# A change to a kernel

A Trainium2 kernel in raw Bass for eight cores. Each change is traced through the code before it is run; then its result is given, and at the end why.

## The inputs

From the reference program:

~~~python
kernel_name = 'mk_xattn_ffn_d2_seqx_r4_23f0f0'
~~~

The reference program's inputs, by name, type and shape, before any split over the cores:

~~~text
x: float32 [2, 1024, 256]
ctx_1024: float32 [2, 64, 256]
L0_xattn_Wq: float32 [256, 512]
L0_xattn_Wk: float32 [256, 512]
L0_xattn_Wv: float32 [256, 512]
L0_xattn_Wo: float32 [512, 256]
L0_xattn_bo: float32 [256]
L0_ffn_W1: float32 [8, 1024, 256]
L0_ffn_b1: float32 [8, 1024]
L0_ffn_W2: float32 [8, 256, 1024]
L0_ffn_b2: float32 [8, 256]
L1_xattn_Wq: float32 [256, 256]
L1_xattn_Wk: float32 [256, 256]
L1_xattn_Wv: float32 [256, 256]
L1_xattn_Wo: float32 [256, 256]
L1_ffn_gamma_x: float32 [256]
L1_ffn_gamma_slot: float32 [256]
L1_ffn_slot_embeds: float32 [8, 128, 256]
L1_ffn_w1: float32 [256, 1024]
L1_ffn_w2: float32 [1024, 256]
~~~

## The kernel

This version passes the check below. Parts that the changes do not touch are left out, as marked.

~~~python
import numpy as np
import concourse.bass as bass
from concourse import mybir
from contextlib import ExitStack
F32 = mybir.dt.float32
F32R = mybir.dt.float32r
ALU = mybir.AluOpType
ACT = mybir.ActivationFunctionType
AXX = mybir.AxisListType.X
CORES = 8
P = 128
BATCH, TOKENS, D = 2, 1024, 256
TILES = TOKENS // P
GROUPS = CORES // BATCH
GT = TOKENS // GROUPS
KT = D // P
KEYS = 64
H0, DH0 = 8, 64
WK = KEYS // GROUPS
H1, DH1 = 16, 16
PAIRS = H1 // 2
PC = 2 * DH1
INTER = 1024
OC = INTER // P
SLOTS = 1024
SM = SLOTS // P
CS = 2 * P
CHUNKS = SLOTS // CS
# ... lines 29 to 70 stand in the diff
PAIR_USERS = [(s[0][0], s[1]) for s in STEPS if s[0] == "T" or s[0] == "L" and s[1] != 3 or s[0] == "L_part" and s[2] == 0]
PAIR_OF = {u: ((n + 1) % 3) for n, u in enumerate(PAIR_USERS)}
PAIR_BEFORE = {u: PAIR_USERS[n - 3] if n >= 3 else None for n, u in enumerate(PAIR_USERS)}
PAIR_BANK = (2, 4, 6)
assert [PAIR_OF[u] for u in (("L", 0), ("L", 1), ("L", 2), ("L", 7), ("T", 6), ("T", 7))] == [1, 2, 0, 1, 2, 0]
PACK = {"ident": P, "ctx": KT * P, "pe": KT * KEYS, "mask_k": P, "mask_v": PC, "gx": KT, "gs": KT, "b1": GROUPS * OC}
def build(nc, x, packed, wq0T, wk0, wv0, wo0, bo, fw, fb2, wkv1T, wqo1T, slot, w1, w2, out):
    es = ExitStack()
    with es:
        base = 1152
        KB = 1024
        def place(name, cols, kb, dt=F32):
            return nc.alloc_sbuf_tensor_at(name, [P, cols], dt, offset=base + int(kb * KB))
        def sem(name):
            return es.enter_context(nc.semaphore(name))
# ... lines 86 to 94 left out
        xTD_hi = place("xTD_hi", KT * TOKENS, 45, F32R)
        xTD_lo = place("xTD_lo", KT * TOKENS, 53, F32R)
        a_hi = place("a_hi", GROUPS * KT * P, 61, F32R)
        a_lo = place("a_lo", GROUPS * KT * P, 65, F32R)
# ... lines 99 to 110 stand in the diff
        pT_hi = place("pT_hi", 2 * P, 210, F32R)
        pT_lo = place("pT_lo", 2 * P, 211, F32R)
        wqo_hi = place("wqo_hi", 2 * KT * D, 109, F32R)
        wqo_lo = place("wqo_lo", 2 * KT * D, 113, F32R)
        wqo_f = place("wqo_f", 2 * KT * D, 113)
        vc = place("vc", PAIRS * PC, 161)
        sig = [place(f"sig{i}", 2 * GT, 163 + 2 * i) for i in range(4)]
        q_hi = [place(f"q_hi{i}", KT * GT, kb, F32R) for i, kb in enumerate((191, 171))]
# ... lines 119 to 122 left out
        for ch, kb in zip("ABCD", (205, 207, 212, 205)):
            lnx[ch] = place(f"ln{ch}", 2 * D, kb)
        for ch, kb in zip("ABC", (175, 214, 218)):
# ... lines 126 to 132 left out
        kT0 = place("kT0", 4 * KEYS, 49)
        vB = place("vB", 2 * 4 * KEYS, 50)
        kc_hi = place("kc_hi", KT * P, 141, F32R)
        kc_lo = place("kc_lo", KT * P, 142, F32R)
        kc_f = place("kc_f", KT * P, 142)
        hcT = place("hcT", KT * KEYS, 139)
        bo_s = place("bo_s", D, 140)
        sq = place("sq", SM * D, 153)
        slot_s = place("slot_s", SM * D, 183)
        own_l = place("own_l", SM * GT, 214)
        top = place("top", GT, 163)
        diag = place("diag", GT, 164)
        part_sum = place("part_sum", 4 * GT, 166)
        e2T_hi = place("e2T_hi", SM * GT, 61, F32R)
        e2T_lo = place("e2T_lo", SM * GT, 69, F32R)
# ... lines 148 to 164 left out
        packs = {}
# ... lines 166 to 169 left out
        ident, ctx_s = packs["ident"], packs["ctx"]
        sc = {}
# ... lines 172 to 180 left out
        bank = [psum[:, i * 512:(i + 1) * 512] for i in range(8)]
        a_bank = (2, 3, 4, 6)
        vw_bank = (7, 6)
        y_bank = (bank[1], bank[3])
        def pair(u):
            b = 0 if u == ("L", 3) else PAIR_BANK[PAIR_OF[u]]
            return psum[:, b * 512:(b + 2) * 512]
# ... lines 188 to 194 stand in the diff
             "consts", "ones_done", "hc_ready", "k0_psum", "v0_psum", "kT0_done", "vB_done", "bo_done", "a_psum", "a_hi_done",
             "a_lo_done", "vw_psum", "vwf_done", "vw_hi_done", "vw_lo_done", "l1_psum", "kc_made", "kc_hi_done",
             "kc_lo_done", "vc_made", "wqo_hi_done", "wqo_lo_done"))
        slot_sq, slot_rs, slot_ready, gg_ready, se_psum, se_hid, se_lod = (sem(n) for n in (
            "slot_sq", "slot_rs", "slot_ready", "gg_ready", "se_psum", "se_hi_done", "se_lo_done"))
        w1_hid, w1_lod, w2_hid, w2_lod, warmed = (sem(n) for n in ("w1_hi_done", "w1_lo_done", "w2_hi_done", "w2_lo_done", "warmed"))
        xT_psum, xT_hid, xT_lod = sem("xT_psum"), sem("xT_hi_done"), sem("xT_lo_done")
        bn_done, st_ready, fl_done, ve_ready, rs_ready, ln_ready = {}, {}, sem("fl_done"), {}, {}, {}
        for ch in "ABCD":
            bn_done[ch] = sem(f"bn_done{ch}")
            st_ready[ch] = sem(f"st_ready{ch}")
            ve_ready[ch] = sem(f"ve_ready{ch}")
            rs_ready[ch] = sem(f"rs_ready{ch}")
# ... lines 208 to 217 stand in the diff
            "l_own", "top_done", "top_psum", "top_neg", "diag_done", "spread_psum", "own_shift", "own_exp", "sum_step", "sum_psum"))
        (l_psum, l_max, l_exp, l_rec, l_norm, t_psum, t_hid, t_lod, sl_psum, slT_hid, slT_lod) = (sem(n) for n in (
            "l_psum", "l_max", "l_exp", "l_rec", "l_norm", "t_psum", "t_hi_done", "t_lo_done",
            "sl_psum", "slT_hi_done", "slT_lo_done"))
        (h_psum, g_act, g_hi, g_lo, p_part, pr_hid, pr_lod, e2_hid, e2_lod, y_psum, y_rec, y_ready) = (sem(n) for n in (
# ... lines 223 to 226 left out
        def f(ap):
            return ap.bitcast(F32)
# ... lines 229 to 235 left out
            tiles = (xTD_hi, xTD_lo) if ch == "D" else (xT_hi[ch], xT_lo[ch])
            s = slice(g * GT, (g + 1) * GT) if ch == "D" else slice(0, GT)
            return [t[:, :].rearrange("p (k n) -> p k n", k=KT)[:, :, s] for t in tiles]
        def xT_bank(ch, g):
            return bank[XT_TURN[ch, g] % 2]
        def quarters(t, q):
            return t[:, q * 512:(q + 1) * 512]
        def wait_pair(eng, u):
# ... lines 244 to 246 left out
            if was[0] == "L":
                eng.wait_ge(l_own, was[1] + 1)
            else:
                eng.wait_ge(t_lod, was[1] + 1)
        block = es.enter_context(nc.Block())
        @block.sync
# ... lines 253 to 262 stand in the diff
                sp.dma_start(pack[:, :], packed).then_inc(in_pack, 16)
            def load_q0():
                sp.dma_start(wq0s[:, :], wq0T).then_inc(in_q0, 16)
            def load_b2():
                sp.wait_ge(consts, 3)
                sp.dma_start(z0[0:1, :], fb2).then_inc(in_b2, 16)
            def load_kv1():
                sp.dma_start(wkv1s[:, :], wkv1T).then_inc(in_kv1, 16)
            def load_qo():
                sp.dma_start(wqo_f[:, :], wqo1T).then_inc(in_qo, 16)
            def load_slot():
                sp.dma_start(slot_s[:, :], slot).then_inc(in_slot, 16)
            steps = {"ld_pack": load_pack, "ld_q0": load_q0, "ld_x": load_x, "ld_w": load_w, "ld_b2": load_b2, "ld_kv1": load_kv1, "ld_qo": load_qo, "ld_slot": load_slot}
            for name, *which in STEPS:
                if name in steps:
# ... lines 278 to 284 stand in the diff
            sp.dma_start(w1_f[:, :], w1).then_inc(in_ew1, 16)
            ov = out.rearrange("(t p) d -> t p d", p=P)
            for u in range(2):
                sp.wait_ge(y_ready, u + 1)
                sp.dma_start(ov[u, :, :], y[u][:, :]).then_inc(out_done, 16)
            sp.wait_ge(out_done, 32)
        @block.gpsimd
        def _(pool):
            g_ = nc.gpsimd
            g_.memset(ones[:, :], 1.0).then_inc(consts, 1)
# ... lines 295 to 333 stand in the diff
                pool.wait_ge(slot_rs, 1)
                g_.tensor_tensor(sc["rss"], sc["ss"], sc["mhalf"], ALU.pow).then_inc(slot_rs, 1)
                pool.wait_ge(slot_rs, 2)
                g_.tensor_scalar(sc["rss"], sc["rss"], float(D) ** 0.5, None, ALU.mult).then_inc(slot_rs, 1)
                pool.wait_ge(slot_rs, 3)
                for i in range(2):
                    rows = slot_s[:, i * (4 * D):(i + 1) * (4 * D)].rearrange("p (m n) -> p m n", m=4)
                    g_.tensor_tensor(rows, rows, sc["rss"][:, 4 * i:4 * i + 4].unsqueeze(2).to_broadcast([P, 4, D]), ALU.mult).then_inc(slot_ready, 1)
            def normed(ch, g):
                pool.wait_ge(xn_hid, g + 1)
                part = slice(g * 2 * D, (g + 1) * 2 * D)
                g_.tensor_tensor(xn_lo[:, part], lnx["D"][:, :], f(xn_hi[:, part]), ALU.subtract).then_inc(xn_lod, 1)
            def heads_v():
                pool.wait_ge(vw_hid, 1)
                g_.tensor_tensor(vw_lo[:, :], vw_f[:, :], f(vw_hi[:, :]), ALU.subtract).then_inc(vw_lod, 1)
            def wqo():
                pool.wait_ge(wqo_hid, 1)
                g_.tensor_tensor(wqo_lo[:, :], wqo_f[:, :], f(wqo_hi[:, :]), ALU.subtract).then_inc(wqo_lod, 1)
            def w2_(i):
                pool.wait_ge(w2_hid, i + 1)
                g_.tensor_tensor(quarters(w2_lo, i), quarters(w2_f, i), f(quarters(w2_hi, i)), ALU.subtract).then_inc(w2_lod, 1)
            def own_sum():
                pool.wait_ge(own_exp, 2)
                g_.tensor_tensor(part_sum[:, :], own_l[:, 0:4 * GT], own_l[:, 4 * GT:8 * GT], ALU.add).then_inc(sum_step, 1)
                pool.wait_ge(sum_step, 1)
# ... lines 359 to 365 stand in the diff
        @block.scalar
        def _(act):
            a_ = nc.scalar
            for dst, src, there in ((wk0s, wk0, in_k0), (wv0s, wv0, in_v0), (wo0s, wo0, in_o0)):
                act.dma_start(dst[:, :], src).then_inc(there, 16)
            act.dma_start(bo_s[:, :], bo.to_broadcast([P, D])).then_inc(in_bo, 16)
            def copy(dst, src, done):
                a_.activation(dst, src, ACT.Copy).then_inc(done, 1)
# ... lines 374 to 379 stand in the diff
            def keys():
                act.wait_ge(consts, 1)
                copy(ones_r[:, :], ones[:, :], ones_done)
                act.wait_ge(k0_psum, 1)
                copy(kT0[:, :], bank[0][:, 0:4 * KEYS], kT0_done)
            def heads_k():
# ... lines 386 to 390 left out
            def heads_v():
                act.wait_ge(vwf_done, 2)
                copy(vw_hi[:, :], vw_f[:, :], vw_hid)
            def softmax(g):
                act.wait_ge(e_in, g + 1)
                a_.activation(probs[:, :], probs[:, :], ACT.Exp, scale=DH0 ** -0.5).then_inc(e_out, 1)
            def probsT(g):
                act.wait_ge(pT_psum, g + 1)
                if g >= 1:
                    act.wait_ge(a_out, g)
                copy(pT_hi[:, :], bank[3][:, 0:2 * P], pT_hid)
            def l1_keys():
                act.wait_ge(kc_made, 1)
                copy(kc_hi[:, :], kc_f[:, :], kc_hid)
            def wqo():
                act.wait_ge(in_qo, 16)
                copy(wqo_hi[:, :], wqo_f[:, :], wqo_hid)
            def csplit(g):
                act.wait_ge(w_used, 4 * g + 4)
# ... lines 410 to 420 stand in the diff
                    last = a_.activation(sq[:, m * D:(m + 1) * D], slot_s[:, m * D:(m + 1) * D], ACT.Square, accum_out=sc["ss"][:, m:m + 1])
                last.then_inc(slot_sq, 1)
            def se(q):
                act.wait_ge(gg_ready, 1)
                act.wait_ge(se_psum, q + 1)
                a_.activation(quarters(se_hi, q), bank[7], ACT.Copy, scale=sc["gg"][:, q // 2:q // 2 + 1]).then_inc(se_hid, 1)
            def query(g):
# ... lines 428 to 430 left out
                copy(q_hi[g % 2][:, :], bank[2], q_hid)
            def sig_(g, j):
# ... lines 433 to 436 left out
                a_.activation(sig[j][:, :], bank[6 + j % 2], ACT.Sigmoid, scale=DH1 ** -0.5).then_inc(s_sig, 1)
            def val(g, ct):
                act.wait_ge(o_part, 2 * g + 2)
                copy(o_hi[:, :], bank[3], o_hid)
            def normed(ch, g):
                act.wait_ge(ln_ready["D"], 2 * g + 2)
                copy(xn_hi[:, g * 2 * D:(g + 1) * 2 * D], lnx["D"][:, :], xn_hid)
            def logits(m):
# ... lines 445 to 447 left out
                a_.activation(ef[m % 3][:, :], pair(("L", m)), ACT.Exp, bias=sc["ncol"][:, m:m + 1],
                              accum_out=sc["zcol"][:, m:m + 1]).then_inc(l_exp, 1)
# ... lines 450 to 464 left out
            def w2_(i):
                act.wait_ge(in_ew2, 16)
                copy(quarters(w2_hi, i), quarters(w2_f, i), w2_hid)
            def hidden(c, j):
# ... lines 469 to 472 left out
                a_.activation(hf[j % 2][:, :], bank[4 + j % 2], ACT.Gelu).then_inc(g_act, 1)
            def expert(c, j):
                if j == 3:
                    act.wait_ge(p_part, 4 * c + 4)
                    copy(quarters(pr_hi, c), bank[0], pr_hid)
            def spread(i):
                act.wait_ge(own_shift, i + 1)
                half = own_l[:, i * 4 * GT:(i + 1) * 4 * GT]
                a_.activation(half, half, ACT.Exp).then_inc(own_exp, 1)
            def own_split(i):
                act.wait_ge(own_exp, i + 1)
# ... lines 484 to 490 stand in the diff
                if name in steps:
                    steps[name](*which)
                if (name, *which) == ("softmax", GROUPS - 1):
                    a_.activation(sc["warm"][:, 0:1], ones[:, 0:1], ACT.Sigmoid).then_inc(warmed, 1)
                if (name, *which) == ("S_out", 2):
                    a_.activation(sc["warm"][:, 1:2], ones[:, 0:1], ACT.Gelu).then_inc(warmed, 1)
        @block.vector
        def _(dve):
            v_ = nc.vector
            def low(dst, src, hi, done):
                v_.tensor_tensor(dst, src, f(hi), ALU.subtract).then_inc(done, 1)
            def stats(ch, g):
# ... lines 503 to 510 left out
            def aggr(ch, g):
# ... lines 512 to 520 left out
                v_.tensor_scalar(sc["floor"], var, LN_EPS, NORM_EPS ** 2 / D, ALU.add, ALU.mult).then_inc(fl_done, 1)
                dve.wait_ge(fl_done, g + 1)
                v_.tensor_tensor(sc["veD"], sc["floor"], var, ALU.max).then_inc(ve_ready["D"], 1)
            def normed(ch, g):
# ... lines 525 to 527 left out
                if g >= 1:
                    dve.wait_ge(xT_psum, XT_TURN[ch, g - 1] + 1)
                for u in range(2):
                    v_.tensor_scalar(lnx[ch][:, u * D:(u + 1) * D], xs[:, (2 * g + u) * D:(2 * g + u + 1) * D],
                                     sc["mv" + ch][:, 2 * u:2 * u + 1], sc["rs" + ch][:, u:u + 1],
# ... lines 533 to 538 stand in the diff
                v_.tensor_tensor(xg(g), xg(g), bank[b], ALU.add).then_inc(x_ready[ch], 1)
            def keys():
# ... lines 541 to 546 stand in the diff
                for par in range(2):
                    rows = slice(DH0 * par, DH0 * (par + 1))
                    v_.tensor_copy(vB[rows, :].rearrange("p (n r j) -> p n r j", r=2, j=WK)[:, :, par, :],
                                   bank[1][rows, 0:4 * KEYS].rearrange("p (n j) -> p n j", j=WK)).then_inc(vB_done, 1)
            def heads_k():
                for i in range(4):
# ... lines 553 to 555 left out
                    v_.tensor_tensor(view(a_lo), bank[a_bank[i]][:, 0:4 * KEYS].rearrange("p (h g j) -> p h g j", h=4, g=GROUPS),
                                     f(view(a_hi)), ALU.subtract).then_inc(a_lod, 1)
                dve.wait_ge(in_bo, 16)
                v_.tensor_scalar(bo_s[:, :], bo_s[:, :], 1.0 / H0, None, ALU.mult).then_inc(bo_done, 1)
            def heads_v():
# ... lines 561 to 568 left out
            def scores_max(g):
# ... lines 570 to 573 left out
            def scores(g):
# ... lines 575 to 578 left out
            def softmax_sum(g):
# ... lines 580 to 583 left out
            def softmax_rec(g):
# ... lines 585 to 588 left out
            def softmax(g):
                dve.wait_ge(rc_done, g + 1)
                v_.tensor_tensor(pv, pv, wide(sc["rc"]), ALU.mult).then_inc(p_ready, 1)
            def probsT(g):
                dve.wait_ge(pT_hid, g + 1)
                low(pT_lo[:, :], bank[3][:, 0:2 * P], pT_hi[:, :], pT_lod)
            def attend(g):
                dve.wait_ge(a_out, g + 1)
                residual("B", g, 6)
            def l1_keys():
# ... lines 599 to 605 left out
            def l1_values():
# ... lines 607 to 609 left out
            def csplit(g):
                dve.wait_ge(c_hid, g + 1)
                low(c_lo[g % 2][:, :], bank[5], c_hi[g % 2][:, :], c_lod)
            def ffn(g):
                dve.wait_ge(b_out, g + 1)
                residual("C", g, 4)
            def se_scale():
                v_.tensor_tensor(sc["gg"], packs["gx"], packs["gs"], ALU.mult).then_inc(gg_ready, 1)
            def se(q):
# ... lines 619 to 621 left out
            def query(g):
                dve.wait_ge(q_hid, g + 1)
                low(q_lo[g % 2][:, :], bank[2], q_hi[g % 2][:, :], q_lod)
            def val(g, ct):
                dve.wait_ge(o_hid, g + 1)
                low(o_lo[:, :], bank[3], o_hi[:, :], o_lod)
            def proj(g):
# ... lines 629 to 646 left out
            def hidden(c, j):
# ... lines 648 to 654 left out
            def expert(c, j):
# ... lines 656 to 658 left out
            def own_top():
                dve.wait_ge(l_own, SM)
                v_.tensor_reduce(top[:, :], own_l[:, :].rearrange("p (m n) -> p n m", m=SM), AXX, ALU.max).then_inc(top_done, 1)
            def own_topT():
# ... lines 663 to 665 left out
                for u in range(2):
                    v_.tensor_scalar(diag[:, u * P:(u + 1) * P], ident, sc["nrow"][:, u:u + 1], None, ALU.mult).then_inc(diag_done, 1)
            def spread(i):
                dve.wait_ge(spread_psum, 1)
                half = own_l[:, i * 4 * GT:(i + 1) * 4 * GT].rearrange("p (m n) -> p m n", m=4)
                v_.tensor_tensor(half, half, bank[7][:, 0:GT].unsqueeze(1).to_broadcast([P, 4, GT]), ALU.add).then_inc(own_shift, 1)
            def own_split(i):
                dve.wait_ge(e2_hid, i + 1)
                half = slice(i * 4 * GT, (i + 1) * 4 * GT)
                low(e2T_lo[:, half], own_l[:, half], e2T_hi[:, half], e2_lod)
            def own_sumT():
                dve.wait_ge(sum_psum, 1)
                v_.reciprocal(sc["rrow"], bank[6][:, 0:2]).then_inc(y_rec, 1)
            def finish():
                dve.wait_ge(y_rec, 1)
                for u in range(2):
# ... lines 682 to 688 stand in the diff
                     "own_sumT_out": own_sumT, "finish": finish}
            for name, *which in STEPS:
                if name in steps:
                    steps[name](*which)
        @block.tensor
        def _(pe_):
# ... lines 695 to 700 stand in the diff
                elif n == 1:
                    pe_.wait_ge(vB_done, 2)
                if n == 0:
                    pe_.wait_ge(kT0_done, 1)
                for k in range(KT):
                    for u in range(2):
# ... lines 707 to 712 stand in the diff
            def project_ctx(b, w, done):
                for ct in range(4):
                    for k in range(KT):
                        last = mm(bank[b][:, ct * KEYS:(ct + 1) * KEYS], w[:, k * 512 + ct * P:k * 512 + (ct + 1) * P],
                                  hcT[:, k * KEYS:(k + 1) * KEYS], start=k == 0, stop=k == KT - 1, skip_group_check=True)
                last.then_inc(done, 1)
            def warm():
                pe_.wait_ge(consts, 1)
                for _ in range(WARM_UP):
                    mm(bank[7][:, 0:P], ones[:, :], ones[:, :], start=True, stop=True, skip_group_check=True)
            def keys():
# ... lines 724 to 726 left out
            def values():
                pe_.wait_ge(in_v0, 16)
                project_ctx(1, wv0s, v0_psum)
            def heads_k():
                pe_.wait_ge(in_q0, 16)
                pe_.wait_ge(kT0_done, 1)
                for k in range(KT):
                    for h in range(H0):
                        par, i = h % 2, h // 2
                        rows = slice(DH0 * par, DH0 * (par + 1))
# ... lines 737 to 739 left out
            def heads_v():
                pe_.wait_ge(vB_done, 2)
                pe_.wait_ge(in_o0, 16)
                for g in range(GROUPS):
                    if g == 2:
                        pe_.wait_ge(a_lod, 4)
                    for ct in range(4):
                        rows, b = slice(PC * ct, PC * (ct + 1)), (ct * GROUPS + g) * 2 * WK
# ... lines 748 to 751 left out
            def l1_keys():
# ... lines 753 to 759 left out
            def l1_values():
                pe_.wait_ge(kc_made, 1)
                for k in range(KT):
                    last = mm(bank[7][:, 0:D], ctx_s[:, k * P:(k + 1) * P], wkv1s[:, (2 * k + 1) * D:(2 * k + 2) * D], start=k == 0, stop=k == KT - 1,
                              skip_group_check=True)
                last.then_inc(l1_psum, 1)
            def se(q):
# ... lines 767 to 776 left out
            def scores(g):
# ... lines 778 to 787 left out
            def probsT(g):
                pe_.wait_ge(p_ready, g + 1)
                if g >= 1:
                    pe_.wait_ge(pT_lod, g)
                for u in range(2):
                    last = nc.tensor.transpose(bank[3][:, u * P:(u + 1) * P], probs[:, u * P:(u + 1) * P], ident)
                last.then_inc(pT_psum, 1)
            def attend(g):
                pe_.wait_ge(pT_lod, g + 1)
                if g == 0:
                    pe_.wait_ge(vw_lod, 1)
                else:
                    pe_.wait_ge(x_ready["B"], g)
                for u in range(2):
# ... lines 802 to 820 stand in the diff
                else:
                    pe_.wait_ge(x_ready["C"], g)
                for u in range(2):
                    o = bank[4][:, u * D:(u + 1) * D]
                    for k in range(KT):
                        split3(o, tokens("B", k, u), both(c_hi[g % 2], c_lo[g % 2], k * D, D), k == 0, False)
                    mm(o, ones_r[:, :], z_lo[g % 2][:, :], start=False, stop=False, skip_group_check=True)
                    last = mm(o, ones_r[:, :], z_hi[g % 2][:, :], start=False, stop=True, skip_group_check=True)
                last.then_inc(b_out, 1)
            def query(g):
                pe_.wait_ge(xT_lod, XT_TURN["C", g] + 1)
                if g == 0:
                    pe_.wait_ge(wqo_lod, 1)
                    pe_.wait_ge(e_in, GROUPS)
# ... lines 835 to 841 left out
            def sig_(g, half):
# ... lines 843 to 849 left out
                for ct in range(KT):
                    for n, (keys, q) in enumerate(((kc_hi, q_lo), (kc_lo, q_hi), (kc_hi, q_hi))):
                        for i in range(2):
                            rows = slice(PC * (2 * half + i), PC * (2 * half + i + 1))
# ... lines 854 to 857 left out
            def val(g, ct):
# ... lines 859 to 870 left out
            def proj(g):
# ... lines 872 to 882 left out
            def L_part(m, g):
# ... lines 884 to 899 left out
            def L(m):
# ... lines 901 to 910 left out
                    last = nc.tensor.transpose(pair(("T", m))[:, t * P:(t + 1) * P], ef[m % 3][:, t * P:(t + 1) * P], ident)
# ... lines 912 to 924 left out
            def hidden(c, j):
# ... lines 926 to 938 left out
            def expert(c, j):
# ... lines 940 to 950 left out
            def own_topT():
# ... lines 952 to 956 left out
            def spread():
                pe_.wait_ge(diag_done, 2)
                mm(bank[7][:, 0:GT], ones[:, :], diag[:, :], start=True, stop=True, skip_group_check=True).then_inc(spread_psum, 1)
            def own_sumT():
# ... lines 961 to 964 left out
            def combine(c):
# ... lines 966 to 976 left out
            steps = {"warm": warm, "keys": keys, "values": values, "heads_k": heads_k, "heads_v": heads_v, "xT": xT, "l1_keys": l1_keys, "l1_values": l1_values, "se": se, "scores": scores, "probsT": probsT, "attend": attend,
# ... lines 978 to 989 left out
def kernel(**inputs):
# ... lines 991 to 1006 left out
    fw = np.stack([a["L0_ffn_W1"].reshape(CORES, P, WPARTS, 2 * D), a["L0_ffn_W2"].transpose(0, 2, 1).reshape(CORES, P, WPARTS, 2 * D)], axis=3)
    fw = c(fw.reshape(CORES, P, WPARTS, 4 * D).transpose(0, 2, 1, 3))
# ... lines 1009 to 1012 left out
    for core in range(CORES):
# ... lines 1014 to 1038 left out
~~~

## The check

Each version is built for the chip and then run in the instruction-level simulator with its race detector on. The run must end, and the outputs must be finite and agree with the reference within bounds. A version can fail by a data race, a semaphore race, a deadlock, NaN or inf, wrong values, a read of memory that it has not written, or a refusal by the build. The simulator fills memory that was never written with NaN and refuses most reads of bytes that still belong to an earlier tile.

## Change 1, to the kernel above

~~~diff
--- before.py
+++ after.py
@@ -29,42 +29,41 @@
 LN_EPS, NORM_EPS = 1e-5, 1e-12
 WARM_UP = 12
 WPARTS = 4
+WBUFS = 3
 ORDER = """
 ld_pack ld_q0 ld_x.0 ld_w.0.0 ld_x.1 ld_w.0.1 ld_w.0.2 ld_w.0.3 ld_x.2 ld_x.3 ld_b2 ld_kv1 ld_w.1.0 ld_w.1.1 ld_w.1.2 ld_w.1.3
-ld_qo ld_slot warm keys keys_out stats.A.0 aggr.A.0 rstd.A.0 values normed.A.0 fuse.0.0 ld_w.2.0 heads_k values_out stats.A.1
-aggr.A.1 heads_k_out bias.0.0 fuse.0.1 ld_w.2.1 xT.A.0 xT_out.A.0 rstd.A.1 heads_v normed.A.1 scores.0 heads_v_out
-scores_max.0 bias.0.1 fuse.0.2 ld_w.2.2 bias.0.2 scores_out.0 bias.0.3 bias_sum.0.0 bias_sum.0.1 stats.A.2 xT.A.1 fuse.0.3
-ld_w.2.3 aggr.A.2 stats.A.3 softmax.0 softmax_sum.0 xT_out.A.1 softmax_rec.0 heads_v_lo rstd.A.2 zsplit.0 l1_keys
-softmax_out.0 probsT.0 csplit.0 scores.1 probsT_out.0 wqo attend.0 fuse.1.0 ld_w.3.0 normed.A.2 scores_max.1 scores_out.1
-fuse.1.1 ld_w.3.1 attend_out.0 softmax.1 xT.A.2 aggr.A.3 bias.1.0 bias.1.1 bias.1.2 bias.1.3 stats.B.0 aggr.B.0 squares.0
-softmax_sum.1 l1_keys_out softmax_rec.1 softmax_out.1 xT_out.A.2 fuse.1.2 ld_w.3.2 squares.1 probsT.1 scores.2 rstd.A.3
-rstd.B.0 normed.B.0 probsT_out.1 xT.B.0 scores_max.2 scores_out.2 softmax.2 normed.A.3 softmax_sum.2 attend.1 fuse.1.3
-ld_w.3.3 xT_out.B.0 attend_out.1 stats.B.1 wqo_lo se_scale xT.A.3 softmax_rec.2 xT_out.A.3 ffn.0 aggr.B.1 bias_sum.1.0
-rstd.B.1 l1_values ffn_out.0 scores.3 csplit.1 softmax_out.2 stats.C.0 probsT.2 l1_values_out probsT_out.2 fuse.2.0
-scores_max.3 se.0 aggr.C.0 scores_out.3 softmax.3 normed.B.1 attend.2 rstd.C.0 normed.C.0 softmax_sum.3 xT.C.0 softmax_rec.3
-attend_out.2 xT_out.C.0 softmax_out.3 se_out.0 bias_sum.1.1 bias.2.0 xT.B.1 query.0 probsT.3 zsplit.1 xT_out.B.1 se.1 bias.2.1
-se_out.1 stats.B.2 bias.2.2 ffn.1 ffn_out.1 se.2 query_out.0 bias.2.3 bias_sum.2.0 stats.C.1 probsT_out.3 fuse.2.1 fuse.2.2
-aggr.C.1 rstd.C.1 aggr.B.2 rstd.B.2 fuse.2.3 se_out.2 normed.C.1 xT.C.1 normed.B.2 bias_sum.2.1 attend.3 xT_out.C.1 se.3
-attend_out.3 xT.B.2 query.1 csplit.2 se_out.3 bias.3.0 xT_out.B.2 sig.0.0 fuse.3.0 stats.B.3 zsplit.2 ffn.2 sig_out.0.0
-query_out.1 ffn_out.2 aggr.B.3 stats.C.2 aggr.C.2 bias.3.1 bias.3.2 bias.3.3 fuse.3.1 sig_out.0.1 sig.0.1 sig_out.0.2 fuse.3.2
-sig_out.0.3 val.0.0 rstd.C.2 normed.C.2 rstd.B.3 xT.C.2 sig.1.0 normed.B.3 xT_out.C.2 val.0.1 bias_sum.3.0 fuse.3.3 xT.B.3
-sig_out.1.0 val_out.0.1 xT_out.B.3 proj.0 proj_out.0 csplit.3 bias_sum.3.1 query.2 stats.D.0 zsplit.3 sig_out.1.1 sig.1.1
-ffn.3 sig_out.1.2 aggr.D.0 query_out.2 val.1.0 sig_out.1.3 sig.2.0 rstd.D.0 ffn_out.3 sig_out.2.0 stats.C.3 aggr.C.3 rstd.C.3
-normed.D.0 val.1.1 normed.C.3 sig_out.2.1 normed_out.D.0 val_out.1.1 sig.2.1 sig_out.2.2 sig_out.2.3 xT.C.3 xT.D.0 xT_out.C.3
-proj.1 query.3 proj_out.1 val.2.0 w2.0 xT_out.D.0 stats.D.1 w2.1 query_out.3 aggr.D.1 val.2.1 val_out.2.1 rstd.D.1 w2.2
-normed.D.1 sig.3.0 sig_out.3.0 normed_out.D.1 sig_out.3.1 proj.2 sig.3.1 sig_out.3.2 proj_out.2 sig_out.3.3 stats.D.2 aggr.D.2
-rstd.D.2 val.3.0 val.3.1 xT.D.1 val_out.3.1 xT_out.D.1 normed.D.2 normed_out.D.2 proj.3 xT.D.2 L_part.0.0 proj_out.3 stats.D.3
-L_part.1.0 aggr.D.3 L_part.0.1 rstd.D.3 xT_out.D.2 L_part.2.0 normed.D.3 normed_out.D.3 xT.D.3 L_part.1.1 xT_out.D.3
-L_part.0.2 L_part.0.3 L_part.1.2 L_part.2.1 L_part.2.2 L_part.1.3 L_out.0 L_part.2.3 T.0 L_out.1 L_out.2 L.3 T_out.0 T.1
-T_out.1 L_out.3 L.4 L_out.4 L.5 T.2 L_out.5 S.0 T_out.2 T.3 T_out.3 w1.0 w1.1 S_out.0 L.6 T.4 L_out.6 T_out.4 w1.2 w1.3 S.1
-T.5 T_out.5 L.7 S_out.1 L_out.7 T.6 own_top T_out.6 S.2 hidden.0.0 hidden_out.0.0 own_topT T.7 T_out.7 hidden.0.1
-hidden_out.0.1 hidden.0.2 hidden_out.0.2 hidden.0.3 own_topT_out S_out.2 S.3 spread w2.3 expert.0.0 expert.0.1 hidden_out.0.3
-hidden.1.0 spread_out.0 spread_out.1 hidden_out.1.0 hidden.1.1 expert.0.2 expert.0.3 hidden_out.1.1 expert_out.0.3 own_sum
-hidden.1.2 hidden_out.1.2 hidden.1.3 hidden_out.1.3 expert.1.0 expert.1.1 expert.1.2 expert.1.3 hidden.2.0 expert_out.1.3
-S_out.3 hidden_out.2.0 hidden.2.1 hidden_out.2.1 hidden.2.2 hidden_out.2.2 hidden.2.3 own_split.0 hidden_out.2.3 expert.2.0
-expert.2.1 hidden.3.0 hidden_out.3.0 expert.2.2 expert.2.3 own_split.1 hidden.3.1 hidden_out.3.1 own_sumT expert_out.2.3
-hidden.3.2 hidden_out.3.2 hidden.3.3 expert.3.0 own_sumT_out expert.3.1 expert.3.2 hidden_out.3.3 expert.3.3 combine.0
-expert_out.3.3 combine.1 combine.2 combine.3 finish
+ld_qo ld_slot warm keys bias keys_out stats.A.0 aggr.A.0 rstd.A.0 values normed.A.0 fuse.0.0 ld_w.2.0 heads_k values_out
+stats.A.1 aggr.A.1 heads_k_out fuse.0.1 ld_w.2.1 xT.A.0 xT_out.A.0 rstd.A.1 heads_v normed.A.1 scores.0 heads_v_out
+scores_max.0 fuse.0.2 ld_w.2.2 scores_out.0 stats.A.2 xT.A.1 fuse.0.3 xT.Z.0 xT_out.Z.0 ld_w.2.3 aggr.A.2 stats.A.3 softmax.0
+softmax_sum.0 xT_out.A.1 softmax_rec.0 heads_v_lo rstd.A.2 l1_keys softmax_out.0 probsT.0 csplit.0 scores.1 probsT_out.0 wqo
+attend.0 fuse.1.0 ld_w.3.0 normed.A.2 scores_max.1 scores_out.1 fuse.1.1 ld_w.3.1 attend_out.0 softmax.1 xT.A.2 aggr.A.3
+stats.B.0 aggr.B.0 squares.0 softmax_sum.1 l1_keys_out softmax_rec.1 softmax_out.1 xT_out.A.2 fuse.1.2 ld_w.3.2 squares.1
+probsT.1 scores.2 rstd.A.3 rstd.B.0 normed.B.0 probsT_out.1 xT.B.0 scores_max.2 scores_out.2 softmax.2 normed.A.3
+softmax_sum.2 attend.1 fuse.1.3 xT.Z.1 xT_out.Z.1 ld_w.3.3 xT_out.B.0 attend_out.1 stats.B.1 wqo_lo se_scale xT.A.3
+softmax_rec.2 xT_out.A.3 ffn.0 aggr.B.1 rstd.B.1 l1_values ffn_out.0 scores.3 csplit.1 softmax_out.2 stats.C.0 probsT.2
+l1_values_out probsT_out.2 fuse.2.0 scores_max.3 se.0 aggr.C.0 scores_out.3 softmax.3 normed.B.1 attend.2 rstd.C.0 normed.C.0
+softmax_sum.3 xT.C.0 softmax_rec.3 attend_out.2 xT_out.C.0 softmax_out.3 se_out.0 xT.B.1 query.0 probsT.3 xT_out.B.1 se.1
+se_out.1 stats.B.2 ffn.1 ffn_out.1 se.2 query_out.0 stats.C.1 probsT_out.3 fuse.2.1 fuse.2.2 aggr.C.1 rstd.C.1 aggr.B.2
+rstd.B.2 fuse.2.3 xT.Z.2 xT_out.Z.2 se_out.2 normed.C.1 xT.C.1 normed.B.2 attend.3 xT_out.C.1 se.3 attend_out.3 xT.B.2 query.1
+csplit.2 se_out.3 xT_out.B.2 sig.0.0 fuse.3.0 stats.B.3 ffn.2 sig_out.0.0 query_out.1 ffn_out.2 aggr.B.3 stats.C.2 aggr.C.2
+fuse.3.1 sig_out.0.1 sig.0.1 sig_out.0.2 fuse.3.2 sig_out.0.3 val.0.0 rstd.C.2 normed.C.2 rstd.B.3 xT.C.2 sig.1.0 normed.B.3
+xT_out.C.2 val.0.1 fuse.3.3 xT.Z.3 xT_out.Z.3 xT.B.3 sig_out.1.0 val_out.0.1 xT_out.B.3 proj.0 proj_out.0 csplit.3 query.2
+stats.D.0 sig_out.1.1 sig.1.1 ffn.3 sig_out.1.2 aggr.D.0 query_out.2 val.1.0 sig_out.1.3 sig.2.0 rstd.D.0 ffn_out.3
+sig_out.2.0 stats.C.3 aggr.C.3 rstd.C.3 normed.D.0 val.1.1 normed.C.3 sig_out.2.1 normed_out.D.0 val_out.1.1 sig.2.1
+sig_out.2.2 sig_out.2.3 xT.C.3 xT.D.0 xT_out.C.3 proj.1 query.3 proj_out.1 val.2.0 w2.0 xT_out.D.0 stats.D.1 w2.1 query_out.3
+aggr.D.1 val.2.1 val_out.2.1 rstd.D.1 w2.2 normed.D.1 sig.3.0 sig_out.3.0 normed_out.D.1 sig_out.3.1 proj.2 sig.3.1
+sig_out.3.2 proj_out.2 sig_out.3.3 stats.D.2 aggr.D.2 rstd.D.2 val.3.0 val.3.1 xT.D.1 val_out.3.1 xT_out.D.1 normed.D.2
+normed_out.D.2 proj.3 xT.D.2 L_part.0.0 proj_out.3 stats.D.3 L_part.1.0 aggr.D.3 L_part.0.1 rstd.D.3 xT_out.D.2 L_part.2.0
+normed.D.3 normed_out.D.3 xT.D.3 L_part.1.1 xT_out.D.3 L_part.0.2 L_part.0.3 L_part.1.2 L_part.2.1 L_part.2.2 L_part.1.3
+L_out.0 L_part.2.3 T.0 L_out.1 L_out.2 L.3 T_out.0 T.1 T_out.1 L_out.3 L.4 L_out.4 L.5 T.2 L_out.5 S.0 T_out.2 T.3 T_out.3
+w1.0 w1.1 S_out.0 L.6 T.4 L_out.6 T_out.4 w1.2 w1.3 S.1 T.5 T_out.5 L.7 S_out.1 L_out.7 T.6 own_top T_out.6 S.2 hidden.0.0
+hidden_out.0.0 own_topT T.7 T_out.7 hidden.0.1 hidden_out.0.1 hidden.0.2 hidden_out.0.2 hidden.0.3 own_topT_out S_out.2 S.3
+spread w2.3 expert.0.0 expert.0.1 hidden_out.0.3 hidden.1.0 spread_out.0 spread_out.1 hidden_out.1.0 hidden.1.1 expert.0.2
+expert.0.3 hidden_out.1.1 expert_out.0.3 own_sum hidden.1.2 hidden_out.1.2 hidden.1.3 hidden_out.1.3 expert.1.0 expert.1.1
+expert.1.2 expert.1.3 hidden.2.0 expert_out.1.3 S_out.3 hidden_out.2.0 hidden.2.1 hidden_out.2.1 hidden.2.2 hidden_out.2.2
+hidden.2.3 own_split.0 hidden_out.2.3 expert.2.0 expert.2.1 hidden.3.0 hidden_out.3.0 expert.2.2 expert.2.3 own_split.1
+hidden.3.1 hidden_out.3.1 own_sumT expert_out.2.3 hidden.3.2 hidden_out.3.2 hidden.3.3 expert.3.0 own_sumT_out expert.3.1
+expert.3.2 hidden_out.3.3 expert.3.3 combine.0 expert_out.3.3 combine.1 combine.2 combine.3 finish
 """
 STEPS = [tuple(int(part) if part.isdigit() else part for part in word.split(".")) for word in ORDER.split()]
 XT_TURN = {s[1:]: n for n, s in enumerate(s for s in STEPS if s[0] == "xT")}
@@ -99,12 +98,11 @@
         vw_hi = place("vw_hi", GROUPS * D, 69, F32R)
         vw_lo = place("vw_lo", GROUPS * D, 73, F32R)
         vw_f = place("vw_f", GROUPS * D, 73)
-        w12r = [place(f"w12r{i}", 2 * OC * D, 77 + 16 * i) for i in range(2)]
-        prod = place("prod", OC * D, 117)
+        w12r = [place(f"w12r{i}", 2 * OC * D, kb) for i, kb in enumerate((77, 93, 145)[:WBUFS])]
+        b1z = place("b1z", GROUPS * OC * PC, 117)
         c_hi = [place(f"c_hi{i}", KT * D, 125 + 4 * i, F32R) for i in range(2)]
         c_lo = [place(f"c_lo{i}", KT * D, 127 + 4 * i, F32R) for i in range(2)]
         z0 = place("z0", GROUPS * D, 133)
-        z = [place(f"z{i}", D, 199 + i) for i in range(2)]
         z_hi = [place(f"z_hi{i}", D, 201 + i, F32R) for i in range(2)]
         z_lo = [place(f"z_lo{i}", D, 203 + i, F32R) for i in range(2)]
         probs = place("probs", 2 * P, 209)
@@ -188,7 +186,7 @@
         in_pack, in_k0, in_v0, in_q0, in_o0, in_bo, in_b2, in_kv1, in_qo, in_slot = (
             sem(n) for n in ("in_pack", "in_k0", "in_v0", "in_q0", "in_o0", "in_bo", "in_b2", "in_kv1", "in_qo", "in_slot"))
         in_x = [sem(f"in_x{i}") for i in range(GROUPS)]
-        in_w = [[sem(f"in_w{i}_{k}") for k in range(WPARTS)] for i in range(2)]
+        in_w = [[sem(f"in_w{i}_{k}") for k in range(WPARTS)] for i in range(WBUFS)]
         in_ew1, in_ew2, out_done = (sem(n) for n in ("in_ew1", "in_ew2", "out_done"))
         (consts, ones_done, hc_ready, k0_psum, v0_psum, kT0_done, vB_done, bo_done, a_psum, a_hid, a_lod, vw_psum, vwf_done,
          vw_hid, vw_lod, l1_psum, kc_made, kc_hid, kc_lod, vc_made, wqo_hid, wqo_lod) = (sem(n) for n in (
@@ -208,10 +206,9 @@
             ln_ready[ch] = sem(f"ln_ready{ch}")
         x_ready = {"B": sem("x1_ready"), "C": sem("x2_ready"), "D": sem("x3_ready")}
         xn_hid, xn_lod = sem("xn_hi_done"), sem("xn_lo_done")
-        (sc_psum, mx_done, e_in, e_out, sm_done, rc_done, p_ready, pT_psum, pT_hid, pT_lod, a_out, w_used, c_hid, c_lod, z_prod, z_step,
-         z_hid, z_lod, b_out) = (sem(n) for n in (
+        (sc_psum, mx_done, e_in, e_out, sm_done, rc_done, p_ready, pT_psum, pT_hid, pT_lod, a_out, w_used, c_hid, c_lod, b1z_ready, b_out) = (sem(n) for n in (
              "sc_psum", "mx_done", "e_in", "e_out", "sm_done", "rc_done", "p_ready", "pT_psum", "pT_hi_done", "pT_lo_done", "a_out",
-             "w_used", "c_hi_done", "c_lo_done", "z_prod", "z_step", "z_hi_done", "z_lo_done", "b_out"))
+             "w_used", "c_hi_done", "c_lo_done", "b1z_ready", "b_out"))
         (q_psum, q_hid, q_lod, s_psum, s_sig, o_part, o_hid, o_lod, c_out) = (sem(n) for n in (
              "q_psum", "q_hi_done", "q_lo_done", "s_psum", "s_sig", "o_part", "o_hi_done", "o_lo_done", "c_out"))
         (l_own, top_done, top_psum, top_neg, diag_done, spread_psum, own_shift, own_exp, sum_step, sum_psum) = (sem(n) for n in (
@@ -253,10 +250,10 @@
         def _(sp):
             def load_w(g, k):
                 part = slice(k * 4 * D, (k + 1) * 4 * D)
-                if g >= 2:
-                    sp.wait_ge(w_used, 4 * (g - 2) + k + 1)
-                    sp.wait_ge(z_prod, 4 * (g - 2) + k + 1)
-                sp.dma_start(w12r[g % 2][:, part], fw[g, k]).then_inc(in_w[g % 2][k], 16)
+                if g >= WBUFS:
+                    sp.wait_ge(w_used, 4 * (g - WBUFS) + k + 1)
+                    sp.wait_ge(xT_psum, XT_TURN["Z", g - WBUFS] + 1)
+                sp.dma_start(w12r[g % WBUFS][:, part], fw[g, k]).then_inc(in_w[g % WBUFS][k], 16)
             def load_x(g):
                 sp.dma_start(xg(g), x[g]).then_inc(in_x[g], 16)
             def load_pack():
@@ -278,7 +275,7 @@
                     steps[name](*which)
             sp.wait_ge(se_lod, 4)
             sp.wait_ge(l1_psum, 2)
-            sp.wait_ge(z_step, 4 * GROUPS)
+            sp.wait_ge(xT_psum, XT_TURN["Z", GROUPS - 1] + 1)
             sp.wait_ge(b_out, GROUPS)
             sp.dma_start(w2_f[:, :], w2).then_inc(in_ew2, 16)
             sp.wait_ge(c_out, GROUPS)
@@ -295,39 +292,14 @@
             g_.memset(vB[:, :], 0.0).then_inc(consts, 1)
             g_.memset(z0[:, :], 0.0).then_inc(consts, 1)
             g_.memset(sc["mhalf"], -0.5).then_inc(consts, 1)
-            pool.wait_ge(consts, 4)
-            def bias(g, k):
-                w2k = w12r[g % 2][:, (4 * k + 2) * D:(4 * k + 4) * D]
-                pool.wait_ge(in_pack, 16)
-                pool.wait_ge(in_w[g % 2][k], 16 * (g // 2 + 1))
-                if k == 0 and g >= 1:
-                    pool.wait_ge(z_step, 4 * g)
-                pair_of = lambda t: t.rearrange("p (c n) -> p c n", c=2)
-                g_.tensor_tensor(pair_of(prod[:, 2 * k * D:2 * (k + 1) * D]), pair_of(w2k), packs["b1"][:, g * OC + 2 * k:g * OC + 2 * k + 2].unsqueeze(2).to_broadcast([P, 2, D]),
-                                 ALU.mult).then_inc(z_prod, 1)
-            def bias_sum(g, i):
-                if i == 0:
-                    pool.wait_ge(z_prod, 4 * g + 4)
-                    g_.tensor_tensor(prod[:, 0:4 * D], prod[:, 0:4 * D], prod[:, 4 * D:8 * D], ALU.add).then_inc(z_step, 1)
-                    return
-                pool.wait_ge(z_step, 4 * g + 1)
-                g_.tensor_tensor(prod[:, 0:2 * D], prod[:, 0:2 * D], prod[:, 2 * D:4 * D], ALU.add).then_inc(z_step, 1)
-                pool.wait_ge(z_step, 4 * g + 2)
-                g_.tensor_tensor(prod[:, 0:D], prod[:, 0:D], prod[:, D:2 * D], ALU.add).then_inc(z_step, 1)
-                pool.wait_ge(z_step, 4 * g + 3)
-                pool.wait_ge(in_b2, 16)
-                if g >= 2:
-                    pool.wait_ge(z_lod, g - 1)
-                g_.tensor_tensor(z[g % 2][:, :], prod[:, 0:D], z0[:, g * D:(g + 1) * D], ALU.add).then_inc(z_step, 1)
+            g_.memset(b1z[:, :], 0.0).then_inc(consts, 1)
+            pool.wait_ge(consts, 5)
             def rstd(ch, g):
                 if ch != "D":
                     pool.wait_ge(st_ready[ch], 2 * g + 2)
                     g_.tensor_scalar(sc["ve" + ch], sc["mv" + ch][:, 1:4:2], LN_EPS, None, ALU.add).then_inc(ve_ready[ch], 1)
                 pool.wait_ge(ve_ready[ch], g + 1)
                 g_.tensor_tensor(sc["rs" + ch], sc["ve" + ch], sc["mhalf"][:, 0:2], ALU.pow).then_inc(rs_ready[ch], 1)
-            def zsplit(g):
-                pool.wait_ge(z_hid, g + 1)
-                g_.tensor_tensor(z_lo[g % 2][:, :], z[g % 2][:, :], f(z_hi[g % 2][:, :]), ALU.subtract).then_inc(z_lod, 1)
             def se_scale():
                 pool.wait_ge(slot_sq, 2)
                 g_.tensor_scalar(sc["ss"], sc["ss"], NORM_EPS ** 2, None, ALU.max).then_inc(slot_rs, 1)
@@ -359,7 +331,7 @@
                 g_.tensor_tensor(part_sum[:, 0:2 * GT], part_sum[:, 0:2 * GT], part_sum[:, 2 * GT:4 * GT], ALU.add).then_inc(sum_step, 1)
                 pool.wait_ge(sum_step, 2)
                 g_.tensor_tensor(part_sum[:, 0:GT], part_sum[:, 0:GT], part_sum[:, GT:2 * GT], ALU.add).then_inc(sum_step, 1)
-            steps = {"heads_v_lo": heads_v, "wqo_lo": wqo, "own_sum": own_sum, "bias": bias, "bias_sum": bias_sum, "rstd": rstd, "zsplit": zsplit, "se_scale": se_scale, "normed_out": normed, "w2": w2_}
+            steps = {"heads_v_lo": heads_v, "wqo_lo": wqo, "own_sum": own_sum, "rstd": rstd, "se_scale": se_scale, "normed_out": normed, "w2": w2_}
             for name, *which in STEPS:
                 if name in steps:
                     steps[name](*which)
@@ -374,6 +346,11 @@
             xT_used = {"A": sc_psum, "B": b_out, "C": q_psum}
             def xT(ch, g):
                 act.wait_ge(xT_psum, XT_TURN[ch, g] + 1)
+                if ch == "Z":
+                    if g >= 2:
+                        act.wait_ge(b_out, g - 1)
+                    copy(z_hi[g % 2][:, :], xT_bank(ch, g)[:, 0:D], xT_hid)
+                    return
                 if ch != "D" and g >= 1:
                     act.wait_ge(xT_used[ch], g)
                 copy(xT_dst(ch, g)[0], xT_bank(ch, g).rearrange("p (k n) -> p k n", k=KT), xT_hid)
@@ -410,11 +387,6 @@
                 if g >= 2:
                     act.wait_ge(b_out, g - 1)
                 copy(c_hi[g % 2][:, :], bank[5], c_hid)
-            def zsplit(g):
-                if g >= 2:
-                    act.wait_ge(b_out, g - 1)
-                act.wait_ge(z_step, 4 * g + 4)
-                copy(z_hi[g % 2][:, :], z[g % 2][:, :], z_hid)
             def squares(i):
                 act.wait_ge(in_slot, 16)
                 for m in range(4 * i, 4 * i + 4):
@@ -484,7 +456,7 @@
                 half = slice(i * 4 * GT, (i + 1) * 4 * GT)
                 copy(e2T_hi[:, half], own_l[:, half], e2_hid)
             steps = {"keys_out": keys, "heads_k_out": heads_k, "heads_v_out": heads_v, "squares": squares,
-                     "xT_out": xT, "softmax": softmax, "probsT_out": probsT, "l1_keys_out": l1_keys, "wqo": wqo, "csplit": csplit, "zsplit": zsplit,
+                     "xT_out": xT, "softmax": softmax, "probsT_out": probsT, "l1_keys_out": l1_keys, "wqo": wqo, "csplit": csplit,
                      "se_out": se, "query_out": query, "sig_out": sig_, "val_out": val, "normed_out": normed, "L_out": logits,
                      "T_out": weights_T, "S_out": slots, "w1": w1_, "w2": w2_, "hidden_out": hidden, "expert_out": expert, "spread_out": spread, "own_split": own_split}
             for name, *which in STEPS:
@@ -533,6 +505,9 @@
                                      ALU.subtract, ALU.mult).then_inc(ln_ready[ch], 1)
             def xT(ch, g):
                 dve.wait_ge(xT_hid, XT_TURN[ch, g] + 1)
+                if ch == "Z":
+                    low(z_lo[g % 2][:, :], xT_bank(ch, g)[:, 0:D], z_hi[g % 2][:, :], xT_lod)
+                    return
                 hi, lo = xT_dst(ch, g)
                 low(lo, xT_bank(ch, g).rearrange("p (k n) -> p k n", k=KT), hi, xT_lod)
             def residual(ch, g, b):
@@ -541,6 +516,9 @@
                 dve.wait_ge(in_pack, 16)
                 v_.tensor_tensor(hcT[:, :].rearrange("p (k s) -> p k s", k=KT), ctx_s.rearrange("p (k c s) -> p k c s", k=KT, c=2)[:, :, 0, :],
                                  packs["pe"].rearrange("p (k s) -> p k s", k=KT), ALU.add).then_inc(hc_ready, 1)
+            def bias():
+                dve.wait_ge(consts, 5)
+                v_.tensor_copy(b1z[:, :].rearrange("p (c n) -> p c n", n=PC)[:, :, 0], packs["b1"]).then_inc(b1z_ready, 1)
             def values():
                 dve.wait_ge(consts, 2)
                 dve.wait_ge(v0_psum, 1)
@@ -682,7 +660,7 @@
                     dve.wait_ge(y_psum, u + 1)
                     v_.scalar_tensor_tensor(out=y[u][:, :], in0=y_bank[u][:, 0:D], scalar=sc["rrow"][:, u:u + 1],
                                             in1=xs[:, u * D:(u + 1) * D], op0=ALU.mult, op1=ALU.add).then_inc(y_ready, 1)
-            steps = {"keys": keys, "values_out": values, "heads_k_out": heads_k, "heads_v_out": heads_v, "stats": stats, "aggr": aggr, "normed": normed, "xT_out": xT, "scores_max": scores_max, "scores_out": scores, "softmax_sum": softmax_sum, "softmax_rec": softmax_rec, "softmax_out": softmax, "probsT_out": probsT, "attend_out": attend,
+            steps = {"keys": keys, "bias": bias, "values_out": values, "heads_k_out": heads_k, "heads_v_out": heads_v, "stats": stats, "aggr": aggr, "normed": normed, "xT_out": xT, "scores_max": scores_max, "scores_out": scores, "softmax_sum": softmax_sum, "softmax_rec": softmax_rec, "softmax_out": softmax, "probsT_out": probsT, "attend_out": attend,
                      "l1_keys_out": l1_keys, "l1_values_out": l1_values, "csplit": csplit, "ffn_out": ffn, "se_scale": se_scale, "se_out": se,
                      "query_out": query, "val_out": val, "proj_out": proj, "L_out": logits, "T_out": weights_T,
                      "S_out": slots, "w1": w1_, "hidden_out": hidden, "expert_out": expert, "own_top": own_top, "own_topT_out": own_topT, "spread_out": spread, "own_split": own_split,
@@ -695,6 +673,9 @@
             mm = nc.tensor.matmul
             def xT(ch, g):
                 n = XT_TURN[ch, g]
+                if ch == "Z":
+                    bias(g, n)
+                    return
                 pe_.wait_ge(ln_ready[ch], 2 * g + 2)
                 if n >= 2:
                     pe_.wait_ge(xT_lod, n - 1)
@@ -707,6 +688,18 @@
                         last = nc.tensor.transpose(xT_bank(ch, g)[:, k * GT + u * P:k * GT + (u + 1) * P],
                                                    lnx[ch][:, u * D + k * P:u * D + (k + 1) * P], ident)
                 last.then_inc(xT_psum, 1)
+            def bias(g, n):
+                pe_.wait_ge(xT_lod, n - 1)
+                if g == 0:
+                    pe_.wait_ge(b1z_ready, 1)
+                    pe_.wait_ge(in_b2, 16)
+                for k in range(WPARTS):
+                    pe_.wait_ge(in_w[g % WBUFS][k], 16 * (g // WBUFS + 1))
+                for c in range(OC):
+                    rows, w2c = slice(PC * (c % 4), PC * (c % 4 + 1)), (4 * (c // 2) + 2 + c % 2) * D
+                    mm(xT_bank("Z", g)[rows, 0:D], b1z[:, (g * OC + c) * PC:(g * OC + c + 1) * PC], w12r[g % WBUFS][:, w2c:w2c + D],
+                       start=c < 4, stop=4 < c, skip_group_check=True)
+                mm(xT_bank("Z", g)[0:PC, 0:D], ident[:, 0:PC], z0[:, g * D:(g + 1) * D], start=False, stop=True, skip_group_check=True).then_inc(xT_psum, 1)
             def tokens(ch, k, u=None):
                 lo, n = (k * GT, GT) if u is None else (k * GT + u * P, P)
                 return both(xT_hi[ch], xT_lo[ch], lo, n)
@@ -802,19 +795,19 @@
                     last = split3(bank[6][:, u * D:(u + 1) * D], both(pT_hi, pT_lo, u * P, P), both(vw_hi, vw_lo, g * D, D), True, True)
                 last.then_inc(a_out, 1)
             def fuse(g, k):
-                pe_.wait_ge(in_w[g % 2][k], 16 * (g // 2 + 1))
+                pe_.wait_ge(in_w[g % WBUFS][k], 16 * (g // WBUFS + 1))
                 if k == 0 and g >= 1:
                     pe_.wait_ge(c_lod, g)
                 for c in (2 * k, 2 * k + 1):
                     w1c, w2c = (4 * k + c % 2) * D, (4 * k + 2 + c % 2) * D
                     for m in range(KT):
-                        last = mm(bank[5][:, m * D:(m + 1) * D], w12r[g % 2][:, w1c + m * P:w1c + (m + 1) * P],
-                                  w12r[g % 2][:, w2c:w2c + D], start=c == 0 and m == 0, stop=c == OC - 1 and m == KT - 1,
+                        last = mm(bank[5][:, m * D:(m + 1) * D], w12r[g % WBUFS][:, w1c + m * P:w1c + (m + 1) * P],
+                                  w12r[g % WBUFS][:, w2c:w2c + D], start=c == 0 and m == 0, stop=c == OC - 1 and m == KT - 1,
                                   skip_group_check=True)
                 last.then_inc(w_used, 1)
             def ffn(g):
                 pe_.wait_ge(c_lod, g + 1)
-                pe_.wait_ge(z_lod, g + 1)
+                pe_.wait_ge(xT_lod, XT_TURN["Z", g] + 1)
                 pe_.wait_ge(xT_lod, XT_TURN["B", g] + 1)
                 if g == 0:
                     pe_.wait_ge(ones_done, 1)
~~~

### Trace

1. Hunks in order.
 - Constants and ORDER: `WBUFS = 3`; `bias` becomes one step; `xT.Z.g`/`xT_out.Z.g` replace `bias.g.k`, `bias_sum`, `zsplit`.
 - Placement: `w12r` gets three buffers at 77, 93 and 145; `prod` and `z` go; `b1z` is placed at 117.
 - Semaphores: `in_w` becomes 3 x 4; `z_prod`, `z_step`, `z_hid`, `z_lod` go; `b1z_ready` is new.
 - SP: `load_w` waits only for `g >= WBUFS`; the w2 load waits on `xT_psum` instead of `z_step`.
 - Pool: a memset of `b1z` (consts reaches 5); the bias arithmetic goes.
 - ACT: `xT` gets a Z branch writing `z_hi`; `zsplit` goes.
 - DVE: `xT` Z branch writes `z_lo`; `bias` fills `b1z`.
 - PE: `bias(g, n)` does nine matmuls into `xT_bank("Z", g)`; `fuse` indexes by `WBUFS`; `ffn` waits on `xT_lod`.

2. Arithmetic of the new bias. `b1z` is 4*8*32 = 1024 columns, 4 KiB at 117..121, inside the old `prod` (117..125). Column 0 of each 32-column group holds b1 and the rest is zero. For c = 0..3, `start=c < 4` opens quadrants 0..3; c = 4..7 adds to the same quadrants. The last matmul adds `ident[:, 0:PC]` times `z0` to rows 0..31, so row 0 gets fb2. `ffn` sums all 128 partitions through `ones_r`, so rows 0, 32, 64 and 96 total the bias. One `first_mm` per quadrant means no group clears another's bits. The value is right.

3. Operands and first writes. Output rows start at 0/32/64/96 with 32 columns, and the operands start at partition 0, so the column tiles are legal. `b1z`: Pool memset, then DVE after `dve.wait_ge(consts, 5)`. `packs["b1"]` is covered by `dve.wait_ge(in_pack, 16)` in `keys`, which precedes `bias` on DVE. PE waits `b1z_ready` and `in_b2`. `z0` is zeroed before fb2 loads (`consts` 3). All 128 rows of the Z bank are written before ACT and DVE read them.

4. Buffer reuse in `w12r`. g = 3 goes to buffer 0 and waits `w_used` k+1 and `xT_psum` 3 (turn of Z.0 is 2). PE starts and completes matmuls in program order, so Z.0's final matmul covers the earlier reads. `in_w[0][k]` then reaches 32, as PE's wait 16*(3//3+1) requires. This holds for buffer 0.

5. Buffer 2: who else owns 145..161? It is 4096 fp32 columns, 16 KiB, so 145..161. The unchanged line `sq = place("sq", SM * D, 153)` takes 2048 columns, 8 KiB: 153..161. Parts k of 4 KiB lie at 145, 149, 153 and 157, so parts 2 and 3 are exactly the two halves of `sq`.

6. Are those writers ordered? `squares(i)` writes `sq[:, m * D:(m + 1) * D]`: m = 0..3 covers 153..157, m = 4..7 covers 157..161. Its only own wait is `act.wait_ge(in_slot, 16)`. `load_w(2, 2)` and `load_w(2, 3)` now skip every wait, since 2 < 3. SP issues them after ld_slot, but issue order is not completion order: the Trainium skill's DMA page says completion is not FIFO per issuing engine.

7. Could ACT be ordered after those loads indirectly? `in_w[2][k]` is waited for only by PE in `fuse(2, k)` and Z.2. Both stand in PE's stream after fuse.2.0, far later than squares.0 and squares.1. ACT waits before squares come from fuse.0, Z.0, softmax and the like, none of which consumes `in_w[2]`. Could the load be ordered after squares? SP's waits before ld_w.2.3 are only `consts` 3. Neither direction is closed, so a DMA write and an ACT write to the same bytes are unordered. If the DMA lands first, squares of slot rows replace W1/W2 parts 2 and 3 that fuse.2.2 and fuse.2.3 read, giving finite wrong weights.

8. The xT turn counters, a second place. Turns: A.0=0, A.1=1, Z.0=2, A.2=3, B.0=4, Z.1=5, A.3=6. But ORDER puts `xT_out.Z.0` before `xT_out.A.1`, and `xT_out.Z.1` before `xT_out.B.0`. Does this deadlock? For Z.0, ACT copies after `xT_psum` 3 and makes `xT_hid` 2; DVE waits `xT_hid` 3, which needs ACT's A.1. Before it ACT has softmax.0, whose `e_in` producer is on left-out lines; scores_out.0 stands before Z.0 on DVE. No cycle shows in the printed lines.

9. Does the swapped order break a count? For Z.1: DVE waits `xT_hid` 6, so both ACT copies are done, then lowers Z.1 (`xT_lod` 5), then B.0 (`xT_lod` 6). PE's xT.A.3, turn 6, uses bank 0 and waits `xT_lod` n-1 = 5, meaning turn 4 (B.0, also bank 0) should be drained. Value 5 is now Z.1's increment, so A.3 transposes may write bank 0 while DVE still reads B.0 there. PE has nothing between xT.Z.1 and xT.A.3 in ORDER, and its `ln_ready` 8 comes from normed.A.3, earlier on DVE. A second race is open. The earlier swap is masked: probsT.0 waits `p_ready`, which follows A.1's low on DVE.

10. The rest. `z_hi` reuse waits `b_out` g-1, and `z_lo` follows it through `xT_hid`. The w2 load's `xT_psum` wait covers Z.3's reads of `z0`. What lies in 145..153 is partly on left-out lines and is not needed.

11. Weighing. The overlap of `w12r[2]` with `sq` is unordered on every schedule and comes early, around ld_w.2.2 and squares.0; the bank 0 race follows at xT.A.3. Wrong values would be a consequence, but the race detector should meet the unordered accesses first. The forecast is a data race.

Verdict before the run: it fails with a data race (chance of passing: 3 in 100).

### Result

The version failed with a data race.

~~~text
RaceCondition: Single-core race (core 0)
WRITE(sq_117) without proper synchronization with prior op WRITE(w12r2_67) that updates in_w2_2 to 16, but this WRITE only waited on in_w2_2 >= 0. The prior op is SDMA packets on HWDGE queue of SP (qSPDynamicHW) engines 0,1,2,3,4,5,6,7,8,9,10,11,12,13,14,15 (#20 on engine 0).
Prior Instruction I-178 :  SP DMACopy out=[dt.float32@w12r2_67_set+2048:[[4096, 128], [1, 1024]]] in=[dt.float32@in_fw_set+1310720:[[1024, 128], [1, 1024]]] queue=qSPDynamicHW mode=Copy oob_is_err=True cce_op=AluOpType.bypass single_packet=False ant_dge_precooked=True  update:S[in_w2_2]+=16
Current Instruction I-338 : ACT Activation wait:S[in_slot]>=16 out=[dt.float32@sq_117_set:[[2048, 128], [1, 256]], dt.float32@small_53_set+138:[[256, 128], [1, 1]]] in=[dt.float32@slot_s_118_set:[[2048, 128], [1, 256]], 0, 1, 0] func=ActivationFunctionType.Square 
~~~

## Trying a fix

Steps 5 to 7 found this fault. The ACT `Square` I-338 writes `sq_117` after waiting only on `in_slot` >= 16, while SP's I-178 loads `w12r2_67` at column 2048, whose `in_w_2_2` count nothing on ACT awaits. Step 9's swapped order is mended too.

~~~diff
--- before.py
+++ after.py
@@ -35,10 +35,10 @@
 ld_qo ld_slot warm keys bias keys_out stats.A.0 aggr.A.0 rstd.A.0 values normed.A.0 fuse.0.0 ld_w.2.0 heads_k values_out
 stats.A.1 aggr.A.1 heads_k_out fuse.0.1 ld_w.2.1 xT.A.0 xT_out.A.0 rstd.A.1 heads_v normed.A.1 scores.0 heads_v_out
-scores_max.0 fuse.0.2 ld_w.2.2 scores_out.0 stats.A.2 xT.A.1 fuse.0.3 xT.Z.0 xT_out.Z.0 ld_w.2.3 aggr.A.2 stats.A.3 softmax.0
-softmax_sum.0 xT_out.A.1 softmax_rec.0 heads_v_lo rstd.A.2 l1_keys softmax_out.0 probsT.0 csplit.0 scores.1 probsT_out.0 wqo
+scores_max.0 fuse.0.2 ld_w.2.2 scores_out.0 stats.A.2 xT.A.1 fuse.0.3 xT.Z.0 ld_w.2.3 aggr.A.2 stats.A.3 softmax.0
+softmax_sum.0 xT_out.A.1 xT_out.Z.0 softmax_rec.0 heads_v_lo rstd.A.2 l1_keys softmax_out.0 probsT.0 csplit.0 scores.1 probsT_out.0 wqo
 attend.0 fuse.1.0 ld_w.3.0 normed.A.2 scores_max.1 scores_out.1 fuse.1.1 ld_w.3.1 attend_out.0 softmax.1 xT.A.2 aggr.A.3
 stats.B.0 aggr.B.0 squares.0 softmax_sum.1 l1_keys_out softmax_rec.1 softmax_out.1 xT_out.A.2 fuse.1.2 ld_w.3.2 squares.1
 probsT.1 scores.2 rstd.A.3 rstd.B.0 normed.B.0 probsT_out.1 xT.B.0 scores_max.2 scores_out.2 softmax.2 normed.A.3
-softmax_sum.2 attend.1 fuse.1.3 xT.Z.1 xT_out.Z.1 ld_w.3.3 xT_out.B.0 attend_out.1 stats.B.1 wqo_lo se_scale xT.A.3
+softmax_sum.2 attend.1 fuse.1.3 xT.Z.1 ld_w.3.3 xT_out.B.0 xT_out.Z.1 attend_out.1 stats.B.1 wqo_lo se_scale xT.A.3
 softmax_rec.2 xT_out.A.3 ffn.0 aggr.B.1 rstd.B.1 l1_values ffn_out.0 scores.3 csplit.1 softmax_out.2 stats.C.0 probsT.2
 l1_values_out probsT_out.2 fuse.2.0 scores_max.3 se.0 aggr.C.0 scores_out.3 softmax.3 normed.B.1 attend.2 rstd.C.0 normed.C.0
@@ -136,5 +136,5 @@
         hcT = place("hcT", KT * KEYS, 139)
         bo_s = place("bo_s", D, 140)
-        sq = place("sq", SM * D, 153)
+        sq = place("sq", SM * D // 2, 121)
         slot_s = place("slot_s", SM * D, 183)
         own_l = place("own_l", SM * GT, 214)
@@ -390,6 +390,8 @@
             def squares(i):
                 act.wait_ge(in_slot, 16)
+                if i == 1:
+                    act.wait_ge(slot_sq, 1)
                 for m in range(4 * i, 4 * i + 4):
-                    last = a_.activation(sq[:, m * D:(m + 1) * D], slot_s[:, m * D:(m + 1) * D], ACT.Square, accum_out=sc["ss"][:, m:m + 1])
+                    last = a_.activation(sq[:, m % 4 * D:(m % 4 + 1) * D], slot_s[:, m * D:(m + 1) * D], ACT.Square, accum_out=sc["ss"][:, m:m + 1])
                 last.then_inc(slot_sq, 1)
             def se(q):
~~~

`sq` shrinks to 4 KiB at 121..125, the half of the old `prod` that `b1z` leaves free, so it no longer meets `w12r[2]`. `slot_sq` orders its reuse. The outputs of Z.0 and Z.1 now follow turn order, so `xT_lod` counts the right bank. The remaining risk is a left-out tile in 145..161, such as one written during the `se` steps, or a later tile on `w12r[0]`, which now holds g = 3. Chance of passing: 60 in 100.

The patched version passed the check.

The count that the try calls `in_w_2_2` is `in_w2_2` in the code and in the message. The run confirms that the moved, halved `sq` and the new turn order pass together; neither part was run alone, and the patched version was not run on a chip. The shared bytes are gone, so this is a cure, and all three `w12r` buffers stay. It gives up separate squares for the two halves: `squares.1` now waits for `slot_sq` 1. The forecast's worry about left-out tiles did not come true in the check.

## Why change 1 failed

Two writes of the same bytes need an order. The race message carries that rule, and the Trainium skill's DMA page adds that only the full completion increment shows that data has landed. Before the change `w12r` ended at 109, so `sq` at 153 met no load of `w12r`.

The second fault has its own rule: when turns are counted on one semaphore, a count of it shows that a given turn is done only if it cannot be reached without that turn's own increment. With Z.1 drained before B.0, `xT_lod` 5 did not show that bank 0 was free.

A chip would likely give wrong values: the load is issued early, so it would likely land first, and the squares would then overwrite weights that `fuse.2.2` and `fuse.2.3` read (not run).

The trace in hindsight. The forecast was right. Steps 5 to 7 decided it: the byte ranges, then both directions of ordering tested.

Step 9's second fault is real by the printed lines, but no run showed it, since the check stopped at the first race. Beyond step 9, `ffn.0` also waits for only `xT_lod` 5 for B.0's low part, which the failing version made at 6. The patched version puts both Z outputs back in turn order, which mends both waits. Steps 8 and 10 rested partly on left-out lines.

To carry over. When a change adds a buffer at a fixed offset and drops a load's waits, add up its byte range against every other fixed placement and look for a wait ordering each shared pair. When turns are counted on one semaphore, check that the consumers run in the same order as the producers' turns, or that another wait covers each swapped pair, as `p_ready` does for A.1.
